# A change to a kernel

A Trainium2 kernel in raw Bass. Each change is traced through the code before it is run; then its result is given, and at the end why.

## The inputs

The reference program's inputs, by name, type and shape:

~~~text
x: float32 [16, 1024, 512]
ctx_768: float32 [16, 64, 384]
L0_xattn_Wq: float32 [512, 512]
L0_xattn_Wk: float32 [384, 512]
L0_xattn_Wv: float32 [384, 512]
L0_xattn_Wo: float32 [512, 512]
L0_xattn_bo: float32 [512]
L0_ffn_gate_w: bfloat16 [32, 512]
L0_ffn_bias: float32 [32]
L0_ffn_W1: bfloat16 [32, 512, 256]
L0_ffn_W3: bfloat16 [32, 512, 256]
L0_ffn_W2: bfloat16 [32, 256, 512]
L0_ffn_sw1: bfloat16 [256, 512]
L0_ffn_sw3: bfloat16 [256, 512]
L0_ffn_sw2: bfloat16 [512, 256]
~~~

## The kernel

This version passes the check below. Parts that the changes do not touch are left out, as marked.

~~~python
from contextlib import ExitStack
import concourse.bass as bass
from concourse import mybir
F32 = mybir.dt.float32
F32R = mybir.dt.float32r
F16 = mybir.dt.float16
BF16 = mybir.dt.bfloat16
I32 = mybir.dt.int32
U32 = mybir.dt.uint32
ALU = mybir.AluOpType
ACT = mybir.ActivationFunctionType
AX = mybir.AxisListType
P = 128
B, S, D = 16, 1024, 512
SKV, DC = 64, 384
H, DH = 8, 64
KD, KC = D // P, DC // P
PAIRS = H // 2
E, TOP, CAP, I = 32, 4, 512, 256
TOKENS = B * S
TILES = TOKENS // P
GROUPS = TILES // 4
TPB = S // P
SLOTS = E * CAP
KI = I // P
ROW = D + E
# ... lines 27 to 31 left out
MAGIC = 1597463007.0
XRING = 5
PAIRB = B // 2
# ... lines 35 to 41 stand in the diff
    t = n - lag
    return t if 0 <= t < TILES else None
def group_at(n, lag):
    g = (n - lag) // 4
    return g if (n - lag) % 4 == 0 and 0 <= g < GROUPS else None
def pair_at(n, lag):
    q = (n - lag) // 2
    return q if (n - lag) % 2 == 0 and 0 <= q < TILES // 2 else None
def roots_at(n):
    k = (n - ROOTS) // 2
    return k if (n - ROOTS) % 2 == 0 and 0 <= k < TILES // 2 + LATER else None
# ... lines 53 to 58 stand in the diff
            if n == max(16 * bp - 1, 0) + 4 * q:
                return bp, q
    return None, None
def kv_jobs_until(n):
    return sum(kv_job(m)[0] is not None for m in range(n + 1))
def after(eng, sem, count):
    if count > 0:
        eng.wait_ge(sem, count)
def build(nc, x, xT, ctxT, wqT, wk, wv, wo, bo, gateT, bias, w1, w3, w2, sw1T, sw3T, sw2T, out):
    x2aug = nc.dram_tensor("x2aug", (TOKENS + PAD, ROW), F32, kind="Internal").ap()
    table = nc.dram_tensor("slot_table", (SLOTS, 1), I32, kind="Internal").ap()
    set_up_and_tokens(nc, x, xT, ctxT, wqT, wk, wv, wo, bo, gateT, bias, sw1T, sw3T, sw2T, out, x2aug, table)
    experts(nc, w1, w3, w2, out, x2aug, table)
def set_up_and_tokens(nc, x, xT, ctxT, wqT, wk, wv, wo, bo, gateT, bias, sw1T, sw3T, sw2T, out, x2aug, table):
    stack = ExitStack()
    with stack:
# ... lines 75 to 78 left out
        def sem(name):
            return stack.enter_context(nc.semaphore(name))
        wqc = sb("wqc", [P, PAIRS, D], F32)
        wo_sb = sb("wo_sb", [P, PAIRS, D], F32)
        wk_sb = sb("wk_sb", [P, KC, H * DH], F32)
        wv_sb = sb("wv_sb", [P, KC, H * DH], F32)
        bo_parts = sb("bo_parts", [SKV, D], F32R)
        head0 = sb("head0", [SKV, P], F32R)
        gate_sb = sb("gate_sb", [P, KD, E], BF16)
        bias_sb = sb("bias_sb", [P, E], F32)
        up_sb = sb("up_sb", [P, KD, 2 * I], BF16)
        down_sb = sb("down_sb", [P, KI, D], F32R)
# ... lines 91 to 95 left out
        tok = sb("tok", [P, TILES], I32)
        xr = sb("xr", [P, 4 * XRING, D], F32)
        xt = sb("xt", [P, KD, P], F32)
        xt_h = sb("xt_h", [P, 2, KD, P], F32R)
        xt_l = sb("xt_l", [P, KD, P], F32R)
        a_h = sb("a_h", [P, 2, KD, D], F32R)
        a_l = sb("a_l", [P, 2, KD, D], F32R)
# ... lines 103 to 105 left out
        kbd = sb("kbd", [P, 2, PAIRS, P], F32)
        vbd = sb("vbd", [P, 2, PAIRS, P], F32)
# ... lines 108 to 113 left out
        x2 = sb("x2", [P, 2, D], F32)
        x2_h = sb("x2_h", [P, D], F16)
        x2_l = sb("x2_l", [P, D], F16)
        x2t_h = sb("x2t_h", [P, 2, KD, 4 * P], F16)
        x2t_l = sb("x2t_l", [P, 2, KD, 4 * P], F16)
        hid = sb("hid", [P, 4 * P], F32)
        ht_h = sb("ht_h", [P, KI, 4 * P], F32R)
        ht_l = sb("ht_l", [P, KI, 4 * P], F32R)
# ... lines 122 to 126 left out
        nb2 = sb("nb2", [P, 2, 2], F32)
        lexp = sb("lexp", [P, 4, E], F32)
        score = sb("score", [P, 4, E], F32)
        biased = sb("biased", [P, 4, E + TOP], F32)
        best = sb("best", [P, 4, 8], F32)
        taken = sb("taken", [P, 4, E + TOP], F32)
        member = sb("member", [P, 4, E], BF16)
        before = sb("before", [P, E], BF16)
# ... lines 135 to 142 left out
        slot = sb("slot", [P, 2, 4, TOP], I32)
        S_ps, TP_ps, O_ps, TX_ps = pb("S_ps"), pb("TP_ps"), pb("O_ps"), pb("TX_ps")
        G_ps, U_ps, PREP_ps, R_ps = pb("G_ps"), pb("U_ps"), pb("PREP_ps"), pb("R_ps")
        logit_ps = R_ps[:, 0:4 * E].rearrange("p (i e) -> p i e", i=4)
# ... lines 147 to 152 left out
        down_ready = sem("token_down_ready")
# ... lines 154 to 162 left out
        x2_stored = [sem(f"x2_stored{g}") for g in range(2)]
        w_stored = [sem(f"w_stored{g}") for g in range(2)]
# ... lines 165 to 171 stand in the diff
        pt_lo, x1_done, x2_lo = sem("pt_lo"), sem("x1_done"), sem("x2_lo")
        bn1, agg1, bn2, agg2 = sem("bn1"), sem("agg1"), sem("bn2"), sem("agg2")
# ... lines 174 to 176 left out
        prep_done, prep_hi, prep_lo = sem("prep_done"), sem("prep_hi"), sem("prep_lo")
        g_done, u_done = sem("g_done"), sem("u_done")
        g_free, u_free = sem("g_free"), sem("u_free")
        th_done, ht_hi, ht_lo = sem("th_done"), sem("ht_hi"), sem("ht_lo")
# ... lines 181 to 190 left out
        ctx_batches = ctxT.rearrange("b (c p) j -> b p c j", p=P)
        def prep_bank(b, j):
# ... lines 193 to 198 stand in the diff
        def x_tile(t):
            return xr[:, t % (4 * XRING), :]
        with nc.Block() as block:
            @block.sync
            def _(sp):
# ... lines 204 to 206 left out
                def load_tokens(g, k):
                    r = g % XRING
                    after(sp, out_stored[r][k], (g // XRING) * 16)
                    if g == 2 and k == 0:
                        sp.wait_ge(fill_stored, (2 * PAD // P + 1) * 16)
                        sp.wait_ge(down_ready, 1)
# ... lines 213 to 216 left out
                def load_turned(t):
                    after(sp, xt_hi, t)
                    after(sp, xt_lo, t)
                    sp.dma_start(xt[:, :, :], xT[t]).then_inc(xt_loaded, 16)
                def set_up():
                    load_context(0)
                    sp.dma_start(wk_sb[:, :, :], wk.rearrange("(c p) d -> p c d", p=P)).then_inc(wk_loaded, 16)
                    sp.dma_start(wqc[:, :, :], wqT.rearrange("(c p) d -> p c d", p=P)).then_inc(wq_loaded, 16)
# ... lines 225 to 228 left out
                    sp.dma_start(wo_sb[:, :, :], wo.rearrange("(c p) d -> p c d", p=P)).then_inc(wo_loaded, 16)
# ... lines 230 to 233 left out
                    sp.dma_start(bias_sb[:, :], bias).then_inc(ffn_loaded, 16)
                    sp.dma_start(up_sb[:, :, 0:I], sw1T.rearrange("(c p) i -> p c i", p=P)).then_inc(ffn_loaded, 16)
                    sp.dma_start(up_sb[:, :, I:2 * I], sw3T.rearrange("(c p) i -> p c i", p=P)).then_inc(ffn_loaded, 16)
                    sp.dma_start(down_raw, sw2T.rearrange("(c p) d -> p c d", p=P)).then_inc(down_loaded, 16)
                    sp.wait_ge(zero_set, 1)
                    for r in range(TOKENS, TOKENS + PAD, P):
                        sp.dma_start(x2aug[r:r + P, :], zrow).then_inc(fill_stored, 16)
                        sp.dma_start(out[r:r + P, :], zrow[:, 0:D]).then_inc(fill_stored, 16)
# ... lines 242 to 244 left out
                def step(n):
                    for bp in range(1, PAIRB):
# ... lines 247 to 274 stand in the diff
                set_up()
                for n in range(STEPS):
                    step(n)
                for r in range(XRING):
                    for k in range(2):
                        sp.wait_ge(out_stored[r][k], len(range(r, GROUPS, XRING)) * 16)
                for r in range(2):
                    sp.wait_ge(x2_stored[r], TILES // 2 * 16)
                for r in range(2):
                    sp.wait_ge(w_stored[r], GROUPS // 2 * 16)
            @block.tensor
            def _(pe):
                def scores(t):
# ... lines 288 to 292 left out
                    pe.wait_ge(xt_lo, t + 1)
# ... lines 294 to 296 left out
                    for kc in range(KD):
                        for left, right in ((high, a_h), (high, a_l), (xt_l, a_h)):
                            last = pe.matmul(S_ps[:, :], left[:, kc, :], right[:, b % 2, kc, :],
                                             start=(m == 0), stop=(m == 3 * KD - 1))
                            m += 1
                    last.then_inc(scores_done, 1)
                def mix(t):
# ... lines 304 to 311 left out
                    for p in range(PAIRS):
                        for left, right in ((pt_h, m_h), (pt_h, m_l), (pt_l, m_h)):
                            last = pe.matmul(O_ps[:, :], left[:, p * P:(p + 1) * P], right[:, b % 2, p, :],
                                             start=(m == 0), stop=(m == 3 * PAIRS - 1))
                            m += 1
                    last.then_inc(o_done, 1)
                def logits(t):
# ... lines 319 to 342 stand in the diff
                    m = 0
                    for c in range(KI):
                        for part in (ht_h, ht_l):
                            last = pe.matmul(bank[:, :], part[:, c, i * P:(i + 1) * P], down_sb[:, c, :],
# ... lines 347 to 352 stand in the diff
                    after(pe, rank_read, g)
                    pe.matmul(rank_ps, earlier[:, :], member[:, :, :], start=True, stop=False)
                    for i in range(3):
                        pe.matmul(rank_ps[:, i + 1:4, :], ones[:, :],
                                  member[:, i:i + 1, :].to_broadcast([P, 3 - i, E]), start=False, stop=False)
                    pe.matmul(rank_ps, ones[0:1, :], first_slot[:, :].unsqueeze(1).to_broadcast([1, 4, E]),
                              start=False, stop=False)
                    pe.matmul(rank_ps, ones[:, :], before[:, :].unsqueeze(1).to_broadcast([P, 4, E]),
                              start=False, stop=True).then_inc(rank_done, 1)
                def kv(n, bp, q):
# ... lines 363 to 368 left out
                    for p in range(PAIRS):
                        for kc in range(KC):
                            last = pe.matmul(kv_ps[:, p, :, :], w[:, kc, p * P:(p + 1) * P], ctx_sb[:, kc, :, :],
                                             start=(kc == 0), stop=(kc == KC - 1))
                    last.then_inc(kv_done, 1)
                def prep_chunk(b, j):
                    bank = prep_bank(b, j)
                    evicted = b * 8 + j if b else (0 if j < KD else j - 2)
                    after(pe, prep_hi, evicted)
                    after(pe, prep_lo, evicted)
                    pe.wait_ge(kv_read, kv_jobs_until(b * 8 + j + 1) if b or j != KD - 1 else 1)
                    if j < KD:
                        if b == 0 and j == 0:
                            pe.wait_ge(wq_ready, PAIRS)
                        for p in range(PAIRS):
                            last = pe.matmul(bank[:, p * P:(p + 1) * P], wqc[:, p, j * P:(j + 1) * P],
                                             kbd[:, b % 2, p, :], start=True, stop=True)
                    else:
                        p = j - KD
# ... lines 388 to 391 left out
                        last = pe.matmul(bank[:, :], vbd[:, b % 2, p, :], wo_sb[:, p, :], start=True, stop=(p > 0))
                        if p == 0:
                            last = pe.matmul(bank[:, :], head0[:, :], bo_parts[:, :], start=False, stop=True)
                    last.then_inc(prep_done, 1)
                def turn_probs(t):
# ... lines 397 to 402 left out
                    for p in range(PAIRS):
                        last = pe.transpose(TP_ps[:, p * P:(p + 1) * P],
                                            prob[:, t % 2, 2 * p:2 * p + 2, :].rearrange("p h j -> p (h j)"),
                                            ident[:, :])
                    last.then_inc(probs_t_done, 1)
                def step(n):
                    t = at(n, SCORES)
                    if t is not None:
                        scores(t)
# ... lines 412 to 446 stand in the diff
                        mix(t)
                for n in range(STEPS):
# ... lines 449 to 454 stand in the diff
                        act.wait_ge(head_set, 1)
                        act.activation(bo_parts[0:1, :], bo_raw[0:1], ACT.Copy).then_inc(bo_hi_set, 1)
                        act.activation(bo_parts[32:33, :], bo_raw[32:33], ACT.Copy).then_inc(bo_hi_set, 1)
                    if n == SCORES + 1:
                        act.wait_ge(down_loaded, 16)
                        act.activation(down_sb[:, :, :], down_raw, ACT.Copy).then_inc(down_ready, 1)
                    b, j = chunk_at(n, 2)
                    if b is not None:
                        act.wait_ge(prep_done, b * 8 + j + 1)
                        if j < KD:
                            after(act, scores_done, b * TPB - TPB)
                            dst = a_h[:, b % 2, j, :]
                        else:
# ... lines 468 to 485 stand in the diff
                        after(act, scores_done, t - 1)
                        act.activation(xt_h[:, t % 2, :, :], xt[:, :, :], ACT.Copy).then_inc(xt_hi, 1)
                    t = at(n, MIX)
                    if t is not None:
                        act.wait_ge(probs_t_done, t + 1)
                        after(act, o_done, t)
                        act.activation(pt_h[:, :], TP_ps[:, :], ACT.Copy).then_inc(pt_hi, 1)
                    t = at(n, SCORES)
                    if t is not None:
                        q = t // 2
                        act.wait_ge(below_done, t + 1)
                        act.wait_ge(root, (q + 1) * NEWTON)
# ... lines 498 to 504 stand in the diff
                        act.activation(lexp[:, :, :], logit_ps, ACT.Exp, scale=-1.0).then_inc(lexp_done, 1)
                    bp, q = kv_job(n)
                    if bp is not None:
# ... lines 508 to 510 left out
                        after(act, prep_done, bp * 16 - (4 if q == 0 else 0))
                        dst, scale = ((kbd, DH ** -0.5), (vbd, 1.0))[q]
                        for h in range(2):
                            r = slice(h * DH, (h + 1) * DH)
# ... lines 515 to 536 stand in the diff
                            pool.wait_ge(fill_stored, (2 * PAD // P + 1) * 16)
                            pool.wait_ge(const_set, 7)
                        pool.wait_ge(slots_ready, g + 1)
                        pool.sem_inc(passed, 1)
                    for q in range(first, end):
                        pool.indirect_dma_start(
# ... lines 543 to 564 stand in the diff
                        pool.tensor_tensor(prob[:, t % 2, :, :], prob[:, t % 2, :, :],
                                           rsum[:, :].unsqueeze(2).to_broadcast([P, H, SKV]), ALU.mult).then_inc(prob_done, 1)
                pool.memset(zrow, 0.0).then_inc(zero_set, 1)
                pool.memset(kbd[:, :, :, :], 0.0).then_inc(zero_set, 1)
                pool.memset(vbd[:, :, :, :], 0.0).then_inc(zero_set, 1)
# ... lines 570 to 585 left out
                pool.iota(tok[:, :], [[P, TILES]], base=0, channel_multiplier=1).then_inc(const_set, 1)
                for n in range(STEPS):
                    step(n)
                for r in range(2):
                    pool.wait_ge(scattered[r], GROUPS // 2 * 256)
            @block.vector
            def _(dve):
                def roots(n, k):
# ... lines 594 to 599 left out
                    if k == 0:
                        if m < TILES // 2:
# ... lines 602 to 610 left out
                    elif k == 1:
                        dve.tensor_scalar(half.bitcast(I32), whole.bitcast(I32), 1, None, ALU.logical_shift_right).then_inc(root, 1)
                    elif k == 2:
                        dve.tensor_scalar(y.bitcast(I32), half.bitcast(I32), -1.0, MAGIC, ALU.mult, ALU.add).then_inc(root, 1)
                    elif k < NEWTON and k % 3 == 0:
                        dve.tensor_tensor(half, y, y, ALU.mult).then_inc(root, 1)
                    elif k < NEWTON and k % 3 == 1:
                        dve.scalar_tensor_tensor(half, half, -0.5, whole, ALU.mult, ALU.mult).then_inc(root, 1)
                    elif k < NEWTON:
                        dve.scalar_tensor_tensor(y, half, 1.5, y, ALU.add, ALU.mult).then_inc(root, 1)
                    elif later >= 0:
                        dve.wait_ge(root, (m + 1) * NEWTON)
                        dve.scalar_tensor_tensor(nb2[:, later % 2, :], mv[:, r, 1, :, 0], -1.0, rs[:, r, 1, :], ALU.mult,
                                                 ALU.mult).then_inc(scaled, 1)
                def stats1(t):
# ... lines 626 to 629 left out
                    dve.bn_stats(st1[:, t % 4, :], x_tile(t)).then_inc(bn1, 1)
# ... lines 631 to 642 left out
                    dve.sem_inc(passed, 1)
                    dve.bn_aggr(mv[:, m % 2, 1, t % 2, :], st2[:, t % 4, :]).then_inc(agg2, 1)
                def gate(g, c):
# ... lines 646 to 657 stand in the diff
                    dve.tensor_scalar(lexp[:, :, :], lexp[:, :, :], 1.0, None, ALU.add).then_inc(lexp_plus, 1)
                def route_sigmoid(g):
# ... lines 660 to 675 left out
                def route_cut(g):
                    dve.wait_ge(best_done, g * 4 + 4)
                    dve.memset(best[:, :, TOP:8], ABSENT).then_inc(cut_done, 1)
# ... lines 679 to 699 left out
                def weigh_ops(g, k):
# ... lines 701 to 705 left out
                    elif k == 1:
                        dve.tensor_reduce(wsum[:, :], wm[:, :, :], AX.X, ALU.add).then_inc(weigh, 1)
                    elif k == 2:
                        dve.tensor_scalar(wsum[:, :], wsum[:, :], 2.0, 2e-12, ALU.mult, ALU.max).then_inc(weigh, 1)
                    elif k == 3:
# ... lines 711 to 722 left out
                def slot_rank(g):
                    dve.wait_ge(over_done, g + 1)
                    dve.scalar_tensor_tensor(place[:, :, :], over[:, :, :], -SKIP, rank_ps, ALU.mult,
                                             ALU.subtract).then_inc(rank_read, 1)
# ... lines 727 to 736 left out
                def slot_list(g):
                    dve.wait_ge(spread, g * 4 + 4)
                    after(dve, scattered[g % 2], (g // 2) * 256)
# ... lines 740 to 751 stand in the diff
                    roots(n, 0)
                    if members is not None:
                        route_mark(members)
                        route_count(members)
                    if slots is not None:
                        slot_place(slots)
                    b, j = chunk_at(n, 2)
                    if b is not None:
                        dve.wait_ge(prep_hi, b * 8 + j + 1)
                        hi, lo = (a_h, a_l) if j < KD else (m_h, m_l)
                        dve.tensor_tensor(lo[:, b % 2, j % KD, :], prep_bank(b, j)[:, :], hi[:, b % 2, j % KD, :].bitcast(F32),
                                          ALU.subtract).then_inc(prep_lo, 1)
                    roots(n, 1)
                    if members is not None:
                        route_before(members)
                        route_member(members)
                    if slots is not None:
                        slot_spread(slots)
                    if s4 is not None:
                        stats1(s4)
# ... lines 772 to 781 stand in the diff
                    if s8 is not None:
                        dve.wait_ge(scores_done, s8 + 1)
                        dve.tensor_reduce(top_s[:, :], heads, AX.X, ALU.max).then_inc(max_done, 1)
                    if weights is not None:
                        weigh_ops(weights, 1)
                    roots(n, 4)
                    if s8 is not None:
                        dve.wait_ge(max_done, s8 + 1)
                        dve.tensor_tensor(heads, heads, top_s[:, :].unsqueeze(2).to_broadcast([P, H, SKV]),
                                          ALU.subtract).then_inc(below_done, 1)
                    if weights is not None:
                        weigh_ops(weights, 2)
                    roots(n, 5)
                    if s9 is not None:
                        dve.wait_ge(pt_hi, s9 + 1)
                        dve.tensor_tensor(pt_l[:, :], TP_ps[:, :], pt_h[:, :].bitcast(F32), ALU.subtract).then_inc(pt_lo, 1)
                    roots(n, 6)
                    if s4 is not None:
                        aggregate1(s4)
                    if weights is not None:
                        weigh_ops(weights, 3)
                    roots(n, 7)
                    if s8 is not None:
                        dve.wait_ge(exp_done, s8 + 1)
                        dve.tensor_reduce(sums[:, :], prob[:, s8 % 2, :, :], AX.X, ALU.add).then_inc(sum_done, 1)
                    roots(n, 8)
                    if weights is not None:
                        weigh_ops(weights, 4)
                    if s8 is not None:
                        dve.wait_ge(sum_done, s8 + 1)
                        after(dve, prob_done, s8)
                        dve.reciprocal(rsum[:, :], sums[:, :]).then_inc(rsum_done, 1)
                    if s10 is not None:
                        dve.wait_ge(x1_done, s10 + 1)
                        after(dve, agg2, s10 - 3)
                        dve.bn_stats(st2[:, s10 % 4, :], x_tile(s10)).then_inc(bn2, 1)
# ... lines 818 to 830 stand in the diff
                    if s10 is not None:
                        aggregate2(s10)
# ... lines 833 to 847 stand in the diff
                dve.memset(mv[:, :, :, :, :], 1.0).then_inc(mv_set, 1)
                dve.memset(head0[:, :].bitcast(F32), 0.0)
# ... lines 850 to 856 left out
                dve.tensor_reduce(mean_q, wqc[:, :, :], AX.X, ALU.add).then_inc(mean_set, 1)
                dve.wait_ge(mean_set, 1)
                dve.tensor_scalar(mean_q, mean_q, 1.0 / D, None, ALU.mult).then_inc(mean_set, 1)
                dve.wait_ge(mean_set, 2)
                for c in range(PAIRS):
                    dve.tensor_scalar(wqc[:, c, :], wqc[:, c, :], mean_q[:, c:c + 1], None,
                                      ALU.subtract).then_inc(wq_ready, 1)
                for n in range(STEPS):
                    if n == 3:
                        dve.wait_ge(bo_hi_set, 2)
                        dve.tensor_tensor(bo_parts[32:33, :], bo_raw[32:33], bo_parts[32:33, :].bitcast(F32),
                                          ALU.subtract).then_inc(bo_ready, 1)
# ... lines 869 to 873 left out
def expert_steps(step):
    for n in range(E + SCATTER):
        step(lambda lag, n=n: n - lag if 0 <= n - lag < E else None)
def experts(nc, w1, w3, w2, out, x2aug, table):
    stack = ExitStack()
    with stack:
# ... lines 880 to 883 left out
        def sem(name):
            return stack.enter_context(nc.semaphore(name))
# ... lines 886 to 889 left out
        up_w = sb("up_w", [P, 4, KD, 2 * I], BF16)
        down_raw = sb("down_raw", [P, 4, KI, D], BF16)
# ... lines 892 to 913 left out
        down_ready, the_done, he_hi = sem("down_ready"), sem("the_done"), sem("he_hi")
# ... lines 915 to 918 left out
        with nc.Block() as block:
            @block.sync
            def _(sp):
                def load_weights(e):
# ... lines 923 to 925 left out
                    for n in range(2):
                        sp.dma_start(up_w[:, r, :, n * I:(n + 1) * I], up_src[n][e]).then_inc(up_loaded[r], 16)
                    if e >= 4:
                        sp.wait_ge(down_ready, e - 4 + 1)
# ... lines 930 to 972 left out
            def _(pe):
                def up_half(bank, e, w0, c):
                    n = 0
                    for kc in range(KD):
                        for part in (xe_h, xe_l):
                            last = pe.matmul(bank[:, :], up_w[:, e % 4, kc, w0 + c * P:w0 + (c + 1) * P],
                                             part[:, e % TURNED, kc, :], start=(n == 0), stop=(n == 2 * KD - 1))
                            n += 1
                    return last
                def up(e, c):
# ... lines 983 to 988 left out
                    up_half(GE_ps[c], e, 0, c).then_inc(ge_done, 1)
                    if e:
                        pe.wait_ge(hie_done, (e - 1) * 2 + c + 1)
                    up_half(UE_ps[c], e, I, c).then_inc(ue_done, 1)
                def turn(e, i):
# ... lines 994 to 998 left out
                    for kc in range(KD):
                        last = pe.transpose(TE_ps[i % 2][:, kc * P:(kc + 1) * P].bitcast(F32R),
                                            rows[:, e % RING, i, kc * P:(kc + 1) * P], ident_r[:, :])
                    last.then_inc(t_done, 1)
                def down(e, i):
                    if i == 0:
                        pe.wait_ge(he_hi, e * 2 + 2)
                        pe.wait_ge(he_lo, e * 2 + 2)
                        pe.wait_ge(down_ready, e + 1)
# ... lines 1008 to 1010 left out
                    for c in range(KI):
                        for part in (he_h, he_l):
                            last = pe.matmul(YE_ps[i % 2][:, :], part[:, e % 2, c, i * P:(i + 1) * P],
                                             down_w[:, e % 2, c, :], start=(n == 0), stop=(n == 2 * KI - 1))
                            n += 1
                    last.then_inc(y_done, 1)
# ... lines 1017 to 1028 left out
            def _(act):
# ... lines 1030 to 1034 left out
                def widen_down(e):
# ... lines 1036 to 1038 left out
                    act.activation(down_w[:, e % 2, :, :], down_raw[:, e % 4, :, :], ACT.Copy).then_inc(down_ready, 1)
                def hidden_hi(e, c):
                    act.wait_ge(hie_done, e * 2 + c + 1)
                    if e >= 2:
                        act.wait_ge(y_done, (e - 2) * CHUNKS + CHUNKS)
                    act.activation(he_h[:, e % 2, c, :], hie[:, c, :], ACT.Copy).then_inc(he_hi, 1)
                def turned_hi(e, i):
# ... lines 1046 to 1048 left out
                    act.activation(xe_h[:, e % TURNED, :, i * P:(i + 1) * P],
                                   TE_ps[i % 2][:, :].rearrange("p (c t) -> p c t", c=KD), ACT.Copy).then_inc(t_hi, 1)
# ... lines 1051 to 1063 left out
                act.activation(ident_r[:, :], ident_f[:, :], ACT.Copy).then_inc(ident_ready, 1)
                expert_steps(step)
            @block.vector
            def _(dve):
                def gate(e, c):
                    dve.wait_ge(the_done, e * 2 + c + 1)
                    if e:
                        dve.wait_ge(hie_done, (e - 1) * 2 + c + 1)
                    dve.scalar_tensor_tensor(gte[:, c, :], the[:, c, :], 1.0, GE_ps[c][:, :], ALU.add,
                                             ALU.mult).then_inc(gte_done, 1)
                def hidden(e, c):
                    dve.wait_ge(ue_done, e * 2 + c + 1)
                    dve.wait_ge(gte_done, e * 2 + c + 1)
                    if e:
                        dve.wait_ge(he_lo, (e - 1) * 2 + c + 1)
                    dve.tensor_tensor(hie[:, c, :], gte[:, c, :], UE_ps[c][:, :], ALU.mult).then_inc(hie_done, 1)
                def hidden_lo(e, c):
                    dve.wait_ge(he_hi, e * 2 + c + 1)
                    dve.tensor_tensor(he_l[:, e % 2, c, :], hie[:, c, :], he_h[:, e % 2, c, :].bitcast(F32),
                                      ALU.subtract).then_inc(he_lo, 1)
                def turned_lo(e, i):
                    dve.wait_ge(t_hi, e * CHUNKS + i + 1)
                    dst = (slice(None), e % TURNED, slice(None), slice(i * P, (i + 1) * P))
                    dve.tensor_tensor(xe_l[dst], TE_ps[i % 2][:, :].rearrange("p (c t) -> p c t", c=KD), xe_h[dst],
                                      ALU.subtract).then_inc(t_lo, 1)
# ... lines 1089 to 1143 left out
~~~

## The check

Each version is built for the chip and then run in the instruction-level simulator with its race detector on. The run must end, and the outputs must be finite and agree with the reference within bounds. A version can fail by a data race, a semaphore race, a deadlock, NaN or inf, wrong values, a read of memory that it has not written, or a refusal by the build. The simulator fills memory that was never written with NaN and refuses most reads of bytes that still belong to an earlier tile.

## Change 1, to the kernel above

~~~diff
--- before.py
+++ after.py
@@ -35,7 +35,9 @@
 X_LOAD, LN1_STATS, ROOTS, XT_LOAD, XT_SPLIT, SCORES, MIX, X1 = 2, 4, 6, 6, 7, 8, 9, 10
 X2, LOGITS, FFN_UP, FFN_DOWN = 13, 14, 17, 19
 ROUTE, MEMBERS, SLOTS_AT, WEIGHTS, OUT, W_STORE, TABLE = 17, 18, 19, 20, 20, 21, 20
-STEPS = TILES - 4 + TABLE + 4
+LAST = TILES - 4
+HELD = GROUPS - 5
+STEPS = LAST + 25
 NEWTON = 12
 LATER = 3
 def at(n, lag):
@@ -53,6 +55,29 @@
 def chunk_at(n, lag):
     b, j = divmod(n - lag, TPB)
     return (b, j) if 0 <= b < B else (None, None)
+def rows_at(n):
+    if n < LAST + X2:
+        return [n - X2] if n >= X2 else []
+    return {LAST + 13: [LAST, LAST + 1], LAST + 15: [LAST + 2, LAST + 3]}.get(n, [])
+def filed_at(n):
+    normal = [n - TABLE] if 0 <= n - TABLE < LAST else []
+    return normal + ([n - TABLE + 1] if LAST <= n - TABLE + 1 < TILES else [])
+def routed_at(n, lag):
+    g = group_at(n, lag)
+    if n == LAST + lag - 1:
+        return GROUPS - 1
+    return g if g != GROUPS - 1 else None
+def shared_at(n):
+    if n < LAST + 12:
+        up = [("up", g, c) for c in range(2) for g in (group_at(n, FFN_UP + c),) if g is not None and g < HELD]
+        down = [("down", g, j) for j in range(2) for g in (group_at(n, FFN_DOWN + j),) if g is not None and g < HELD]
+        return up + down
+    u, d, g = "up", "down", HELD
+    return {12: [(u, g, 0)], 13: [(u, g, 1)], 14: [(u, g + 1, 0), (d, g, 0)], 15: [(d, g, 1), (u, g + 1, 1)],
+            16: [(u, g + 2, 0)], 17: [(d, g + 1, 0), (d, g + 1, 1)], 18: [(u, g + 2, 1)],
+            19: [(u, g + 3, 0), (d, g + 2, 0), (d, g + 2, 1)], 20: [(u, g + 3, 1), (u, g + 4, 0)],
+            21: [(d, g + 3, 0), (d, g + 3, 1)], 22: [(u, g + 4, 1)], 23: [(d, g + 4, 0), (d, g + 4, 1)]}.get(n - LAST, [])
+TURN_OF = {piece: k for k, piece in enumerate(p for n in range(STEPS) for p in shared_at(n))}
 def kv_job(n):
     for bp in range(PAIRB):
         for q in range(2):
@@ -165,7 +190,7 @@
         scattered = [sem(f"scattered{g}") for g in range(2)]
         xt_hi, xt_lo = sem("xt_hi"), sem("xt_lo")
         scores_done, probs_t_done, o_done = sem("scores_done"), sem("probs_t_done"), sem("o_done")
-        x2_turned, logits_done = sem("x2_turned"), sem("logits_done")
+        x2_turned, logits_done = [sem(f"x2_turned{k}") for k in range(2)], sem("logits_done")
         max_done, below_done, sum_done, rsum_done = sem("max_done"), sem("below_done"), sem("sum_done"), sem("rsum_done")
         exp_done, pt_hi, x2_done, x2_hi = sem("exp_done"), sem("pt_hi"), sem("x2_done"), sem("x2_hi")
         prob_done = sem("prob_done")
@@ -193,6 +218,22 @@
             if b:
                 return PREP_ps
             return (PREP_ps, U_ps, G_ps, O_ps, U_ps, G_ps, O_ps, U_ps)[j]
+        def turned_rows(g):
+            if g == GROUPS - 3:
+                both = wqc[:, :, :].rearrange("p a d -> p (a d)").bitcast(F16).rearrange("p (w c t) -> p w c t", w=2, c=KD)
+                return both[:, 0], both[:, 1]
+            if g == GROUPS - 2:
+                both = wo_sb[:, :, :].rearrange("p a d -> p (a d)").bitcast(F16).rearrange("p (w c t) -> p w c t", w=2, c=KD)
+                return both[:, 0], both[:, 1]
+            if g == GROUPS - 1:
+                return tuple(w[:, :, :, :].rearrange("p b q j -> p (b q j)").bitcast(F16).rearrange("p (c t) -> p c t", c=KD)
+                             for w in (kbd, vbd))
+            return x2t_h[:, g % 2], x2t_l[:, g % 2]
+        def row_parts(t):
+            if t > LAST and t % 2:
+                both = xt[:, :, :].rearrange("p c t -> p (c t)").bitcast(F16)
+                return both[:, 0:D], both[:, D:2 * D]
+            return x2_h[:, :], x2_l[:, :]
         def x_pair(g, k):
             r = 4 * (g % XRING) + 2 * k
             return xr[:, r:r + 2, :]
@@ -247,28 +288,30 @@
                         if n == 16 * bp - 4:
                             sp.wait_ge(kv_done, bp * 2)
                             load_context(bp)
-                    for k in range(2):
-                        g = group_at(n, OUT + k)
-                        if g is not None:
-                            sp.wait_ge(g_free, g * 4 + 3 + k)
-                            sp.wait_ge(u_free, g * 4 + 3 + k)
+                    for kind, g, k in shared_at(n - 1):
+                        if kind == "down":
+                            sp.wait_ge(g_free, TURN_OF[kind, g, k] + 1)
+                            sp.wait_ge(u_free, TURN_OF[kind, g, k] + 1)
                             sp.dma_start(out_pairs[2 * g + k], x_pair(g, k)).then_inc(out_stored[g % XRING][k], 16)
                     q = pair_at(n, X_LOAD)
                     if q is not None and q >= 4:
                         load_tokens(q // 2, q % 2)
-                    g = group_at(n, W_STORE)
+                    g = routed_at(n, W_STORE)
                     if g is not None:
                         sp.wait_ge(w_ready, g + 1)
                         sp.dma_start(w_groups[g][:, :, D:ROW], wfull[:, g % 2]).then_inc(w_stored[g % 2], 16)
-                    t = at(n, X2)
-                    if t is not None:
+                    for t in rows_at(n):
                         sp.wait_ge(x2_done, t + 1)
                         sp.dma_start(x2_tiles[t][:, 0:D], x2[:, t % 2, :]).then_inc(x2_stored[t % 2], 16)
                         g, i = t // 4, t % 4
-                        after(sp, u_done, g * 4 - 6)
-                        for n_lo, part, turned in ((x2_hi, x2_h, x2t_h), (x2_lo, x2_l, x2t_l)):
+                        if g < GROUPS - 3:
+                            if g >= 2:
+                                sp.wait_ge(u_done, TURN_OF["up", g - 2, 1] + 1)
+                        else:
+                            sp.wait_ge(prep_done, B * 8 - (4 if g == GROUPS - 3 else 0))
+                        for n_lo, part, turned in zip((x2_hi, x2_lo), row_parts(t), turned_rows(g)):
                             sp.wait_ge(n_lo, t + 1)
-                            sp.dma_start_transpose(turned[:, g % 2, :, i * P:(i + 1) * P], part[:, :]).then_inc(x2_turned, 16)
+                            sp.dma_start_transpose(turned[:, :, i * P:(i + 1) * P], part).then_inc(x2_turned[t % 2], 16)
                     t = at(n, XT_LOAD)
                     if t:
                         load_turned(t)
@@ -319,24 +362,24 @@
                     g, i = t // 4, t % 4
                     if t == 0:
                         pe.wait_ge(ffn_loaded, 4 * 16)
-                    pe.wait_ge(x2_turned, t * 32 + 32)
+                    pe.wait_ge(x2_turned[t % 2], (t // 2 + 1) * 32)
                     if i == 0:
                         after(pe, lexp_done, g)
                     if i == 1:
                         after(pe, rank_read, g)
                     m = 0
                     for kc in range(KD):
-                        for part in (x2t_h, x2t_l):
-                            last = pe.matmul(logit_ps[:, i, :], part[:, g % 2, kc, i * P:(i + 1) * P],
+                        for part in turned_rows(g):
+                            last = pe.matmul(logit_ps[:, i, :], part[:, kc, i * P:(i + 1) * P],
                                              gate_sb[:, kc, :], start=(m == 0), stop=(m == 2 * KD - 1))
                             m += 1
                     last.then_inc(logits_done, 1)
                 def up_half(bank, w0, g, c):
                     m = 0
                     for kc in range(KD):
-                        for part in (x2t_h, x2t_l):
+                        for part in turned_rows(g):
                             last = pe.matmul(bank[:, :], up_sb[:, kc, w0 + c * P:w0 + (c + 1) * P],
-                                             part[:, g % 2, kc, :], start=(m == 0), stop=(m == 2 * KD - 1))
+                                             part[:, kc, :], start=(m == 0), stop=(m == 2 * KD - 1))
                             m += 1
                     return last
                 def down_tile(bank, i):
@@ -347,6 +390,20 @@
                                              start=(m == 0), stop=(m == 2 * KI - 1))
                             m += 1
                     return last
+                def shared_up(g, c):
+                    after(pe, g_free, TURN_OF["up", g, c])
+                    up_half(G_ps, 0, g, c).then_inc(g_done, 1)
+                    after(pe, u_free, TURN_OF["up", g, c])
+                    up_half(U_ps, I, g, c).then_inc(u_done, 1)
+                def shared_down(g, j):
+                    if g == 0 and j == 0:
+                        pe.wait_ge(down_ready, 1)
+                    pe.wait_ge(ht_hi, g * 2 + 2)
+                    pe.wait_ge(ht_lo, g * 2 + 2)
+                    pe.wait_ge(g_free, TURN_OF["down", g, j])
+                    down_tile(G_ps, 2 * j).then_inc(g_done, 1)
+                    pe.wait_ge(u_free, TURN_OF["down", g, j])
+                    down_tile(U_ps, 2 * j + 1).then_inc(u_done, 1)
                 def rank(g):
                     pe.wait_ge(member_done, g + 1)
                     after(pe, counted, 2 * g)
@@ -412,35 +469,24 @@
                     t = at(n, MIX)
                     if t is not None:
                         turn_probs(t)
-                    t = at(n, LOGITS)
-                    if t is not None:
+                    for t in rows_at(n - 1):
                         logits(t)
                     bp, q = kv_job(n)
                     if bp is not None:
                         kv(n, bp, q)
-                    for c in range(2):
-                        g = group_at(n, FFN_UP + c)
-                        if g is not None:
-                            after(pe, g_free, g * 4 + c)
-                            up_half(G_ps, 0, g, c).then_inc(g_done, 1)
-                            after(pe, u_free, g * 4 + c)
-                            up_half(U_ps, I, g, c).then_inc(u_done, 1)
-                    for j in range(2):
-                        g = group_at(n, FFN_DOWN + j)
-                        if g is not None:
-                            if g == 0 and j == 0:
-                                pe.wait_ge(down_ready, 1)
-                            pe.wait_ge(ht_hi, g * 2 + 2)
-                            pe.wait_ge(ht_lo, g * 2 + 2)
-                            pe.wait_ge(g_free, g * 4 + 2 + j)
-                            down_tile(G_ps, 2 * j).then_inc(g_done, 1)
-                            pe.wait_ge(u_free, g * 4 + 2 + j)
-                            down_tile(U_ps, 2 * j + 1).then_inc(u_done, 1)
+                    late = n >= LAST + 12
+                    for k, (kind, g, part) in enumerate(shared_at(n)):
+                        if kind == "up":
+                            shared_up(g, part)
+                        else:
+                            shared_down(g, part)
+                        if late and k == 0 and routed_at(n, MEMBERS) is not None:
+                            rank(routed_at(n, MEMBERS))
                     b, j = chunk_at(n, 1)
                     if b is not None:
                         prep_chunk(b, j)
-                    g = group_at(n, MEMBERS)
-                    if g is not None:
+                    g = routed_at(n, MEMBERS)
+                    if g is not None and not late:
                         rank(g)
                     t = at(n, MIX)
                     if t is not None:
@@ -449,6 +495,11 @@
                     step(n)
             @block.scalar
             def _(act):
+                def hidden_hi(g, c):
+                    act.wait_ge(u_free, TURN_OF["up", g, c] + 1)
+                    if g:
+                        act.wait_ge(u_done, TURN_OF["down", g - 1, 1] + 1)
+                    act.activation(ht_h[:, c, :], hid[:, :], ACT.Copy).then_inc(ht_hi, 1)
                 def step(n):
                     if n == 2:
                         act.wait_ge(bo_loaded, 32)
@@ -468,18 +519,21 @@
                             after(act, o_done, b * TPB - TPB)
                             dst = m_h[:, b % 2, j - KD, :]
                         act.activation(dst, prep_bank(b, j)[:, :], ACT.Copy).then_inc(prep_hi, 1)
-                    t = at(n, X2)
-                    if t is not None:
+                    for t in rows_at(n):
                         q = t // 2
                         act.wait_ge(scaled, q + 1)
-                        after(act, x2_lo, t - 1)
-                        after(act, x2_stored[t % 2], t // 2 * 16)
-                        act.activation(x2[:, t % 2, :], x_tile(t), ACT.Identity,
-                                       bias=nb2[:, q % 2, t % 2:t % 2 + 1],
+                        after(act, x2_stored[t % 2], q * 16)
+                        act.activation(x2[:, t % 2, :], x_tile(t), ACT.Identity, bias=nb2[:, q % 2, t % 2:t % 2 + 1],
                                        scale=rs[:, (q + LATER) % 2, 1, t % 2:t % 2 + 1]).then_inc(x2_done, 1)
                         act.wait_ge(x2_done, t + 1)
-                        after(act, x2_turned, t * 32)
-                        act.activation(x2_h[:, :], x2[:, t % 2, :], ACT.Copy).then_inc(x2_hi, 1)
+                        after(act, x2_lo, t - 1)
+                        if t == LAST + 1:
+                            act.wait_ge(xt_lo, TILES)
+                        elif t > LAST:
+                            act.wait_ge(x2_turned[t % 2], q * 32)
+                        elif t:
+                            act.wait_ge(x2_turned[(t - 1) % 2], ((t - 1) // 2 + 1) * 32)
+                        act.activation(row_parts(t)[0], x2[:, t % 2, :], ACT.Copy).then_inc(x2_hi, 1)
                     t = at(n, XT_SPLIT)
                     if t is not None:
                         act.wait_ge(xt_loaded, t * 16 + 16)
@@ -498,7 +552,7 @@
                         after(act, probs_t_done, t - 1)
                         act.activation(prob[:, t % 2, :, :], S_ps[:, :].rearrange("p (h j) -> p h j", h=H), ACT.Exp,
                                        scale=rs[:, q % 2, 0, t % 2:t % 2 + 1]).then_inc(exp_done, 1)
-                    g = group_at(n, ROUTE)
+                    g = routed_at(n, ROUTE)
                     if g is not None:
                         act.wait_ge(logits_done, g * 4 + 4)
                         after(act, score_done, g)
@@ -515,22 +569,20 @@
                             last = act.activation(dst[r, :, :, h * SKV:(h + 1) * SKV],
                                                   kv_ps[r].rearrange("p q b j -> p b q j"), ACT.Copy, scale=scale)
                         last.then_inc(kv_read, 1)
-                    for c in range(2):
-                        g = group_at(n, FFN_UP + c)
-                        if g is not None:
-                            act.wait_ge(g_done, g * 4 + c + 1)
+                    for kind, g, c in shared_at(n):
+                        if kind == "up":
+                            if g >= HELD and (g, c) != (HELD, 0):
+                                hidden_hi(g - 1 + c, 1 - c)
+                            act.wait_ge(g_done, TURN_OF["up", g, c] + 1)
                             after(act, ht_lo, g * 2 + c)
                             act.activation(hid[:, :], G_ps[:, :], ACT.Tanh, scale=0.5).then_inc(th_done, 1)
-                            act.wait_ge(u_free, g * 4 + c + 1)
-                            after(act, u_done, g * 4)
-                            act.activation(ht_h[:, c, :], hid[:, :], ACT.Copy).then_inc(ht_hi, 1)
+                            if g < HELD or (g, c) == (GROUPS - 1, 1):
+                                hidden_hi(g, c)
                 for n in range(STEPS):
                     step(n)
             @block.gpsimd
             def _(pool):
                 def file(t, first, end):
-                    if t is None:
-                        return
                     g, i = t // 4, t % 4
                     if i == 0 and first == 0:
                         if g == 0:
@@ -543,22 +595,23 @@
                             table, bass.IndirectOffsetOnAxis(ap=slot[:, g % 2, i, q:q + 1], axis=0),
                             tok[:, t:t + 1], None, bounds_check=SLOTS - 1, oob_is_err=False).then_inc(scattered[g % 2], 16)
                 def step(n):
-                    for c in range(2):
-                        g = group_at(n, FFN_UP + c + 1)
-                        if g is not None:
+                    for kind, g, c in shared_at(n - 1):
+                        if kind == "up" and g < HELD:
                             pool.wait_ge(ht_hi, g * 2 + c + 1)
-                            after(pool, g_done, g * 4)
-                            after(pool, u_done, g * 4)
+                            if g:
+                                pool.wait_ge(u_done, TURN_OF["down", g - 1, 1] + 1)
                             pool.tensor_tensor(ht_l[:, c, :], hid[:, :], ht_h[:, c, :].bitcast(F32),
                                                ALU.subtract).then_inc(ht_lo, 1)
-                    file(at(n, TABLE), 0, 2)
+                    for t in filed_at(n):
+                        file(t, 0, 2)
                     t = at(n, XT_SPLIT)
                     if t is not None:
                         pool.wait_ge(xt_hi, t + 1)
                         after(pool, scores_done, t)
                         pool.tensor_tensor(xt_l[:, :, :], xt[:, :, :], xt_h[:, t % 2, :, :].bitcast(F32),
                                            ALU.subtract).then_inc(xt_lo, 1)
-                    file(at(n, TABLE), 2, TOP)
+                    for t in filed_at(n):
+                        file(t, 2, TOP)
                     t = at(n, SCORES)
                     if t is not None:
                         pool.wait_ge(rsum_done, t + 1)
@@ -646,12 +699,16 @@
                     dve.wait_ge(th_done, g * 2 + c + 1)
                     dve.scalar_tensor_tensor(hid[:, :], hid[:, :], 1.0, G_ps[:, :], ALU.add, ALU.mult).then_inc(g_free, 1)
                 def hidden(g, c):
-                    dve.wait_ge(u_done, g * 4 + c + 1)
-                    dve.wait_ge(g_free, g * 4 + c + 1)
+                    dve.wait_ge(u_done, TURN_OF["up", g, c] + 1)
+                    dve.wait_ge(g_free, TURN_OF["up", g, c] + 1)
                     dve.tensor_tensor(hid[:, :], hid[:, :], U_ps[:, :], ALU.mult).then_inc(u_free, 1)
+                def hidden_lo(g, c):
+                    dve.wait_ge(ht_hi, g * 2 + c + 1)
+                    dve.wait_ge(u_done, TURN_OF["down", g - 1, 1] + 1)
+                    dve.tensor_tensor(ht_l[:, c, :], hid[:, :], ht_h[:, c, :].bitcast(F32), ALU.subtract).then_inc(ht_lo, 1)
                 def residual(g, j, bank, done, free):
                     o = x_tile(g * 4 + 2 * j + (1 if bank is U_ps else 0))
-                    dve.wait_ge(done, g * 4 + 3 + j)
+                    dve.wait_ge(done, TURN_OF["down", g, j] + 1)
                     dve.scalar_tensor_tensor(o, bank[:, :], 0.5, o, ALU.mult, ALU.add).then_inc(free, 1)
                 def route_scores(g):
                     dve.wait_ge(lexp_done, g + 1)
@@ -740,12 +797,11 @@
                     dve.tensor_scalar(slot[:, g % 2, :, :], slot_f[:, :, 0:TOP], -1.0, TOPSLOT, ALU.mult,
                                       ALU.add).then_inc(slots_ready, 1)
                 def step(n):
-                    s4, s8, s9, s10, s13 = at(n, LN1_STATS), at(n, SCORES), at(n, MIX), at(n, X1), at(n, X2)
-                    early, members = group_at(n, ROUTE), group_at(n, MEMBERS)
-                    slots, weights = group_at(n, SLOTS_AT), group_at(n, WEIGHTS)
+                    s4, s8, s9, s10 = at(n, LN1_STATS), at(n, SCORES), at(n, MIX), at(n, X1)
+                    early, members = routed_at(n, ROUTE), routed_at(n, MEMBERS)
+                    slots, weights = routed_at(n, SLOTS_AT), routed_at(n, WEIGHTS)
                     heads = S_ps[:, :].rearrange("p (h j) -> p h j", h=H)
-                    up = [group_at(n, FFN_UP + c) for c in range(2)]
-                    down = [group_at(n, FFN_DOWN + j) for j in range(2)]
+                    pieces = shared_at(n)
                     if s10 is not None:
                         dve.wait_ge(o_done, s10 + 1)
                         dve.tensor_tensor(x_tile(s10), x_tile(s10), O_ps[:, :], ALU.add).then_inc(x1_done, 1)
@@ -772,10 +828,15 @@
                     if slots is not None:
                         slot_list(slots)
                     roots(n, 2)
-                    if s13 is not None:
-                        dve.wait_ge(x2_hi, s13 + 1)
-                        after(dve, x2_turned, s13 * 32)
-                        dve.tensor_tensor(x2_l[:, :], x2[:, s13 % 2, :], x2_h[:, :], ALU.subtract).then_inc(x2_lo, 1)
+                    for t in rows_at(n):
+                        dve.wait_ge(x2_hi, t + 1)
+                        if t == LAST + 1:
+                            dve.wait_ge(xt_lo, TILES)
+                        elif t > LAST:
+                            dve.wait_ge(x2_turned[t % 2], t // 2 * 32)
+                        elif t:
+                            dve.wait_ge(x2_turned[(t - 1) % 2], ((t - 1) // 2 + 1) * 32)
+                        dve.tensor_tensor(row_parts(t)[1], x2[:, t % 2, :], row_parts(t)[0], ALU.subtract).then_inc(x2_lo, 1)
                     if weights is not None:
                         weigh_ops(weights, 0)
                     roots(n, 3)
@@ -818,13 +879,14 @@
                     roots(n, 9)
                     if early is not None:
                         route_scores(early)
-                    for c in range(2):
-                        if up[c] is not None:
-                            gate(up[c], c)
                     roots(n, 10)
-                    for j in range(2):
-                        if down[j] is not None:
-                            residual(down[j], j, G_ps, g_done, g_free)
+                    for kind, g, k in pieces[:1]:
+                        if kind == "up":
+                            if g >= HELD and (g, k) != (HELD, 0):
+                                hidden_lo(g - 1 + k, 1 - k)
+                            gate(g, k)
+                        else:
+                            residual(g, k, G_ps, g_done, g_free)
                     roots(n, 11)
                     if early is not None:
                         route_sigmoid(early)
@@ -833,15 +895,24 @@
                     roots(n, 12)
                     if early is not None:
                         route_bias(early)
-                    for c in range(2):
-                        if up[c] is not None:
-                            hidden(up[c], c)
-                    for j in range(2):
-                        if down[j] is not None:
-                            residual(down[j], j, U_ps, u_done, u_free)
+                    for kind, g, k in pieces[:1]:
+                        if kind == "up":
+                            hidden(g, k)
+                        else:
+                            residual(g, k, U_ps, u_done, u_free)
                     if early is not None:
                         route_best(early)
                         route_cut(early)
+                    for kind, g, k in pieces[1:]:
+                        if kind == "up":
+                            hidden_lo(g - 1 + k, 1 - k)
+                            gate(g, k)
+                            hidden(g, k)
+                        else:
+                            residual(g, k, G_ps, g_done, g_free)
+                            residual(g, k, U_ps, u_done, u_free)
+                    if (("up", GROUPS - 1, 1)) in pieces:
+                        hidden_lo(GROUPS - 1, 1)
                     if members is not None:
                         slot_over(members)
                         slot_rank(members)
~~~

### Trace

1. Hunks in order.
- Constants: TILES=128, GROUPS=32, so LAST=124, HELD=27, STEPS=149 (formerly 148).
- New schedules `rows_at`, `filed_at`, `routed_at`, `shared_at` and the table `TURN_OF`.
- `x2_turned` becomes two semaphores, indexed by t%2.
- `turned_rows` and `row_parts` reuse `wqc`, `wo_sb`, `kbd`, `vbd` and `xt` as F16.
- SP: output stores follow `shared_at(n - 1)`, and stores and transposes follow `rows_at(n)`.
- PE: logits follow `rows_at(n - 1)`; `shared_up`/`shared_down` use G_ps and U_ps; `rank` moves after the first shared piece in late steps.
- ACT: `hidden_hi` is deferred for held groups, and the `x2_lo` wait moves below the x2 write.
- Pool: `ht_l` only for g < HELD, and filing by `filed_at`.
- DVE: `hidden_lo` for held groups, the rows loop, and the pieces loop.

2. Normal part of `shared_at`. Group 0: up at n=17, 18 and down at 19, 20, one piece per step. `TURN_OF` gives 4g+c for up and 4g+2+j for down, equal to the old counts. Group 26 ends at n=124 with turn 107. Counts agree.

3. Held order from n=136: u27,0; u27,1; u28,0, d27,0; d27,1, u28,1; u29,0; d28 twice; u29,1; u30,0, d29 twice; u30,1, u31,0; d30 twice; u31,1; d31 twice (n=147). Can the deferred halves deadlock? At n=138 ACT runs `hidden_hi(27,1)` before the Tanh of (28,0). That Tanh waits `ht_lo` 56, given by DVE `hidden_lo(27,1)`, which precedes `gate(28,0)`. `shared_down(27,0)` waits for `ht_hi` 56 and `ht_lo` 56, both supplied before it needs anything later. At n=139 `hidden_hi(28,0)` waits for d27,1, which PE issues first. At n=146 `hidden_lo(31,1)` comes after the pieces. These shared pieces do not block each other.

4. `ht_lo` changes its incrementer from Pool (54 counts) to DVE. Can the two overlap? DVE's first waits for `ht_hi` 55 and for `u_done` of d26,1, and d26 itself waited for `ht_lo` 54. Ordered.

5. Reused memory. `wqc` and `wo_sb` are 8 KiB per partition, 4096 F16 = 2·4·512; `kbd` and `vbd` are 4 KiB each, 2048 = 4·512. SP waits for `prep_done` 124 before group 29 writes `wqc` (b=15, j=3 is the last reader) and 128 before groups 30 and 31. Closed by
`sp.wait_ge(prep_done, B * 8 - (4 if g == GROUPS - 3 else 0))`.
`xt` is 1024 F16, two halves of 512; tile 125 waits for `xt_lo` 128, which follows the last `xt_hi`. Tile 127 waits for `x2_turned[1]` at 63·32, which covers tile 125. Ordered.

6. ACT now writes `x2[:, t % 2]` before its `x2_lo` wait. Can DVE's subtraction for t-2 still be reading? Through t=125 the preceding tile's wait on `x2_turned` covers it: for t=125, tile 124 waited for `x2_turned[1]` at 62·32, which includes tile 123's low transpose. For t=126 the `scaled` wait of 64 is met by DVE at n=138, behind `lo(124)` and `lo(125)` of n=137 in a queue the Trainium skill's PSUM page calls strict FIFO. That closes the reading.

7. `x2_turned` counts. Tiles on one parity: PE wants (t//2+1)·32. Tile t+2 is not split until tile t's transposes are complete (normal: the t+1 copy waits for them; late: t=126 waits for 63·32 on semaphore 0, t=127 the same on 1). No early fill.

8. Late logits on PE. `rows_at(137)` returns [124, 125], so at n=138 PE runs `logits(124)` and then `logits(125)`. Tile 125 has g=31, i=1, and the unchanged lines give
`if i == 1:` / `after(pe, rank_read, g)`, a wait for `rank_read` >= 31. What has provided 31?

9. `rank_read` rises by one in `slot_rank(g)`:
`dve.scalar_tensor_tensor(place..., rank_ps, ...).then_inc(rank_read, 1)`. It is called once per group, at the DVE step where `members = routed_at(n, MEMBERS)`. Groups 0 to 29 give 30; group 29 comes at n=134. The 31st needs `slot_rank(30)`. `routed_at(138, 18)`: n is not LAST+17=141, and (138-18)/4=30, so group 30 is handled at n=138. Its operand `rank_ps` is what `rank(30)` produces, signalled by `rank_done`. The wait on `rank_done` is in left-out lines, but the read must follow `rank(30)` for the value to exist. The one-per-group count also fits `after(pe, rank_read, g)` inside `rank(g)`.

10. Where does PE issue `rank(30)`? Only two call sites exist. At n=138 `late` is true (138 >= 136), so the call stands inside the loop over `shared_at(138)`, after k=0, which is `shared_up(28, 0)`. That loop comes after
`for t in rows_at(n - 1): logits(t)`. So the PE queue holds: `logits(124)`, a wait for `rank_read` 31, `logits(125)`, `shared_up(28, 0)`, `rank(30)`. The waiting PE stands ahead of the instruction whose result DVE needs before raising that semaphore.

11. Is that order old? Before, tile 4g+1 had logits at n=4g+15 and `rank(g-1)` ran at 4g+14, one step earlier. A middle trip still does: `logits(61)` (g=15) at n=75 waits for 15, and `rank(14)` is at n=74. For the last group the tiles come in pairs: tile 125 moves from n=139 to 138, and `rank(30)` stays at 138. Tile 124 (i=0) waits only for `lexp_done` 31, which the Exp of group 30 gives at n=137. So only the i=1 wait crosses.

12. Could DVE pass anyway? It reaches `slot_over(30)` and `slot_rank(30)` at the end of step 138. Before that, its first piece `gate(28, 0)` needs `th_done`, hence the `g_done` of `shared_up(28, 0)`, which PE has also not issued. So DVE stops at that printed wait, ahead of any unseen line, and cannot raise `rank_read`. ACT's Tanh stops on the same `g_done`. The cycle closes on printed lines alone.

13. Other places: `filed_at` gives tiles 124 to 127 at n=143 to 146, after tile 123 at the same n=143, and `slots_at` for group 31 is n=142, so the order holds. The last output store is at n=148, inside STEPS.

14. Weighed: the reuse and the moved waits close. The PE wait at n=138 for a count that needs a later PE instruction is met on every schedule and precedes any output from the last groups. The forecast is a deadlock.

Verdict before the run: it deadlocks (chance of passing: 4 in 100).

### Result

The version deadlocked.

~~~text
DeadlockException: Deadlock detected!
simulate(): machine quiescent with 43 timeline(s) still parked — deadlock:
  core 0 I-10627: parked on SemWait { wait: SyncWait { sync_type: semaphore, id: 195, ant_name: Some("rank_read"), wait_mode: sem_ge_imm, wait_value: Some(31), wait_reg: None }, receive_overhead_ns: 29 }
  core 0 I-106
~~~

## Trying a fix

Steps 8 to 12 found this: the parked wait, `rank_read` at least 31, is the one in `logits(125)`. The message is cut after it. Only `logits(126)` and `logits(127)` follow `rank(30)` on PE, so the last group's wait belongs at tile 126.

~~~diff
--- before.py
+++ after.py
@@ -366,5 +366,5 @@
                     if i == 0:
                         after(pe, lexp_done, g)
-                    if i == 1:
+                    if i == (2 if g == GROUPS - 1 else 1):
                         after(pe, rank_read, g)
                     m = 0
~~~

Tile 125 no longer waits, and `rank(29)` was already read, because tile 121 waited for 30. `rank(30)` follows at n=138, and tile 126 at n=140 still waits for 31, so no TensorE write meets the read. The remaining held steps supply their counts in order. The main risk is a race hidden so far: the `x2` overwrite at tile 126 rests on VectorE queue order, and group 31 is routed one step early against left-out lines. Chance of passing: 77 in 100.

The patched version passed the check.

The pass confirms that the cycle was the only fault that this check found; the patched version was not run on a chip. The patch cures it: tiles 124 and 125 keep their pairing, and tile 126 still waits for the read, so nothing is given up. "Only `logits(126)` and `logits(127)` follow" holds among logits alone: `shared_down(27, 0)` follows too. Tile 125 still waits on `x2_turned[1]`.

## Why change 1 failed

The rule is in the code: PE meets its waits in program order, so a wait may ask only for a count whose chain of producers, through other engines included, has no link behind that wait on the same queue. Before the change, the one-step distance from `rank(g - 1)` to tile 4g+1 supplied that order. A chip would be expected to hang as well (not run): the Trainium skill's hang page lists an unsatisfiable set of semaphore waits as a cause of hangs.

The trace in hindsight. The forecast of a deadlock was right, and steps 8 to 12 decided it.

Step 11 has one false statement: "Tile 124 (i=0) waits only for `lexp_done` 31". `logits` also makes it wait on `x2_turned[0]` at 63·32 = 2016. The finding stands, since SP's transposes supply that count.

Step 6 rests on left-out lines for `scaled` reaching 64 at n=138, because the assignment of `later` is not printed. Step 9 says itself that the `rank_done` wait is left out, and step 12 avoids needing it. Step 12's phrase "ahead of any unseen line" is too broad: `route_mark(members)` and `route_count(members)` stand earlier in DVE's step 138 and their bodies are left out. The finding stands, since DVE gets no further than `gate(28, 0)`, which comes before `slot_rank(30)`.

The deadlocked run does not settle steps 3 to 7 beyond n=138; the patched version keeps the lines that they rest on and passed.

To carry over. When a change moves a semaphore wait earlier or a producer of its count later, find where the producer chain is issued, counting what each producer's own queue must first get past, and check that no link stands behind the wait on the waiting engine's queue.
